# A change to a kernel

A Trainium2 kernel in raw Bass. Each change is traced through the code before it is run; then its result is given, and at the end why.

## The inputs

From the reference program:

~~~python
kernel_name = 'mk_recurrent_d1_jaxref_r8_341a5f'
_drawn_inputs = setup_inputs
def setup_inputs(seed: int=0):
    np.random.seed(seed)
    _w = jnp.asarray
    def _L0_attn_setup():
        import jax, jax.numpy as jnp
        import numpy as np
        import math
        B, S, DM = (1, 256, 512)
        H, HKV, HD = (32, 8, 128)
        EPS = 1e-06
        NEG_INF = -1e+30
        def _alibi_slopes(n_heads: int) -> np.ndarray:
            start = 2 ** (-2 ** (-(math.log2(n_heads) - 3)))
            return np.array([start * start ** i for i in range(n_heads)], dtype=np.float32)
        def _rmsnorm(t, w):
            tf = t.astype(jnp.float32)
            inv = jax.lax.rsqrt(jnp.mean(tf * tf, axis=-1, keepdims=True) + EPS)
            return (tf * inv * w).astype(t.dtype)
        key = jax.random.key(seed)
        ks = jax.random.split(key, 5)
        std = 0.02
        return {'x': jax.random.normal(ks[0], (B, S, DM), dtype=jnp.float32), 'Wq': jax.random.normal(ks[1], (H * HD, DM), dtype=jnp.float32) * std, 'Wk': jax.random.normal(ks[2], (HKV * HD, DM), dtype=jnp.float32) * std, 'Wv': jax.random.normal(ks[3], (HKV * HD, DM), dtype=jnp.float32) * std, 'Wo': jax.random.normal(ks[4], (H * HD, DM), dtype=jnp.float32).T * (std / math.sqrt(2 * 32)), 'q_norm_w': jnp.ones((HD,), dtype=jnp.float32), 'k_norm_w': jnp.ones((HD,), dtype=jnp.float32)}
    _L0_attn_in = _L0_attn_setup()
    def _L0_ffn_setup():
        import jax, jax.numpy as jnp
        import numpy as np
        B, S, H, I = (4, 256, 512, 1376)
        key = jax.random.key(seed)
        k0, k1, k2, k3 = jax.random.split(key, 4)
        scale = 0.02
        return {'x': jax.random.normal(k0, (B, S, H), dtype=jnp.float32), 'w_gate': jax.random.normal(k1, (I, H), dtype=jnp.float32) * scale, 'w_up': jax.random.normal(k2, (I, H), dtype=jnp.float32) * scale, 'w_down': jax.random.normal(k3, (H, I), dtype=jnp.float32) * scale}
    _L0_ffn_in = _L0_ffn_setup()
    _d = {'L0_attn_x': _L0_attn_in['x'], 'L0_attn_Wq': _L0_attn_in['Wq'], 'L0_attn_Wk': _L0_attn_in['Wk'], 'L0_attn_Wv': _L0_attn_in['Wv'], 'L0_attn_Wo': _L0_attn_in['Wo'], 'L0_attn_q_norm_w': _L0_attn_in['q_norm_w'], 'L0_attn_k_norm_w': _L0_attn_in['k_norm_w'], 'L0_ffn_w_gate': _L0_ffn_in['w_gate'], 'L0_ffn_w_up': _L0_ffn_in['w_up'], 'L0_ffn_w_down': _L0_ffn_in['w_down']}
    _x0 = _d['L0_attn_x']
    _d['L0_attn_x'] = jax.random.normal(jax.random.fold_in(jax.random.key(seed), 1), (2, 1024, 512), dtype=_x0.dtype)
    del _x0
    return _d
def setup_inputs(seed=0):
    import zlib
    import numpy as np
    out = dict(_drawn_inputs(seed))
    spreads = {'L0_attn_q_norm_w': (1.0, 0.6), 'L0_attn_k_norm_w': (1.0, 0.6)}
    factors = {'L0_attn_Wq': 8.0,
     'L0_attn_Wk': 8.0,
     'L0_attn_Wv': 8.0,
     'L0_attn_Wo': 8.0,
     'L0_ffn_w_gate': 8.0,
     'L0_ffn_w_up': 8.0,
     'L0_ffn_w_down': 8.0}
    for name, (base, spread) in spreads.items():
        noise = np.random.default_rng([zlib.crc32(name.encode()), seed]).standard_normal(out[name].shape)
        drawn = base * np.exp(spread * noise) if base else spread * noise
        out[name] = jnp.asarray(drawn.astype(out[name].dtype))
    for name, factor in factors.items():
        out[name] = (out[name] * factor).astype(out[name].dtype)
    return out
~~~

## The kernel

This version passes the check below. Parts that the changes do not touch are left out, as marked.

~~~python
from contextlib import ExitStack
import numpy as np
import concourse.bass as bass
from concourse import mybir
F32 = mybir.dt.float32
F32R = mybir.dt.float32r
I32 = mybir.dt.int32
ALU = mybir.AluOpType
ACT = mybir.ActivationFunctionType
AX = mybir.AxisListType
P = 128
B, S, D = 2, 1024, 512
TILES = S // P
DC = D // P
H, HKV = 32, 8
G = H // HKV
UNITS = HKV
INNER = 1376
FC = -(-INNER // P)
HALVES = 2
CHUNKS = HALVES * FC
CHAINS = UNITS * TILES + HALVES
HT = TILES // HALVES
BANK = 512
KV = 2 * P
NW = D + KV
NGU = 2 * DC * P
NCH = NGU + D
NQK = (G + 1) * P
VBUFS = 4
GATES = 3
MASK = 2.0 ** 110
LN_EPS, RMS_EPS = 1e-5, 1e-6
RSQRT_SEED, RSQRT_C0, RSQRT_C1 = float(0x5F1FFFF9), 0.703952253 * 2.38924456, 0.703952253
CHAIN = 11
HEAD_CHUNKS = [-(-(i + 1) * P // BANK) for i in range(TILES)]
SCORE_AT = [G * sum(HEAD_CHUNKS[:i]) for i in range(TILES + 1)]
SCORES = SCORE_AT[TILES]
TURNS = TILES * (TILES + 1) // 2
BEFORE = [TILES] + list(range(1, TILES))
RING_PER_STEP = 2
TURN_AT = [sum(BEFORE[1:i + 1]) - BEFORE[i] for i in range(TILES)] + [TURNS - TILES]
RBANKS = 3
RING = TURNS + RING_PER_STEP * TILES
RING_AT = [RING_PER_STEP - TILES]
# ... lines 46 to 48 left out
SKIPS = [RING_AT[2], RING_AT[5]]
RING_BANK = [(r + sum(r >= skip for skip in SKIPS)) % RBANKS for r in range(RING)]
assert (RING + len(SKIPS)) % RBANKS == 0
SLOTS = 4
LAG = 2
def ring_bank(r):
    return RING_BANK[r % RING]
def last_use(r):
    return next(q for q in range(r - 1, r - 2 * RBANKS, -1) if ring_bank(q) == ring_bank(r))
def shape_of_step(i, first):
    chunks = G * HEAD_CHUNKS[i] if i < TILES else 0
    turns = 0 if first and i == 0 else TILES if i == TILES else BEFORE[i]
    return chunks, turns, max(chunks, turns + LAG if turns else 0)
def build(nc, x, w_qkv, w_o, w_ffn, q_norm, k_norm, rel, slopes, inv_slopes, ident_in, out):
    ctx = ExitStack()
    with ctx:
        def sb(name, shape, dt=F32):
            return ctx.enter_context(nc.sbuf_tensor(name, shape, dt))
        def psum(name, shape):
            return ctx.enter_context(nc.psum_tensor(name, shape, F32))
        def sem(name):
            return ctx.enter_context(nc.semaphore(name))
# ... lines 71 to 79 left out
        probs = [sb("probs0", [P, G, S - P]), sb("probs1", [P, G, S])]
        pT_hi, pT_lo = sb("pT_hi", [P, SLOTS, G * P], F32R), sb("pT_lo", [P, SLOTS, G * P], F32R)
        attT_hi, attT_lo = sb("attT_hi", [P, G * P], F32R), sb("attT_lo", [P, G * P], F32R)
        natural = sb("natural", [P, 3 * NQK])
        qk = [natural[:, k * NQK:(k + 1) * NQK] for k in range(2)]
        qk_sq = natural[:, 2 * NQK:3 * NQK]
        v_nat = sb("v_nat", [P, VBUFS, P])
        rel_sb, ident = sb("rel_sb", [P, S]), sb("ident", [P, P])
        slope, inv_slope = sb("slope", [P, G]), sb("inv_slope", [P, G + 1])
        norm_w, wcol = sb("norm_w", [P, 2]), sb("wcol", [P, 1])
        low_min = sb("low_min", [P, 2, G, 2])
        row_sum, rec = sb("row_sum", [P, 2, G]), sb("rec", [P, G])
        sq_sum, rq = sb("sq_sum", [P, G + 1]), sb("rq", [P, G + 1])
        rs_x, rs_a, rs_y, rs_z = [sb(name, [P, TILES + G + 1]) for name in ("rs_x", "rs_a", "rs_y", "rs_z")]
        stats, mv = sb("stats", [P, TILES, 6]), sb("mv", [P, TILES, 2])
        w_raw = qkv_raw[:, :, :].rearrange("p c n -> p (c n)")
        f_raw = [w_raw[:, k * NCH:(k + 1) * NCH] for k in range(2)]
        gu_hi, gu_lo = [[w[:, k * NGU:(k + 1) * NGU] for k in range(2)] for w in (kv_hi, kv_lo)]
        d_hi, d_lo = [[w[:, k, :] for k in range(2)] for w in (qT_hi, qT_lo)]
        probs0 = probs[0][:, :, :].rearrange("p g n -> p (g n)")
        f_silu = [probs0[:, k * BANK:(k + 1) * BANK] for k in range(2)]
        f_prod = [probs0[:, (2 + k) * BANK:(3 + k) * BANK] for k in range(2)]
        f_gate = [probs0[:, (4 + k) * BANK:(5 + k) * BANK] for k in range(GATES)]
        x_again = o_raw[:, :].rearrange("p (t d) -> p t d", d=D)
        xn = probs[1][:, :, :].rearrange("p g n -> p (g n)").rearrange("p (t d) -> p t d", d=D)
        qkv_ps = psum("qkv_ps", [P, 2 * BANK])
        score_ps = psum("score_ps", [P, 2, BANK])
        ring_ps = psum("ring_ps", [P, RBANKS, BANK])
        out_ps = psum("out_ps", [P, BANK])
        gate_ps = [score_ps[:, k, :] for k in range(2)]
        up_ps = [qkv_ps[:, k * BANK:(k + 1) * BANK] for k in range(2)]
        down_ps = [ring_ps[:, k, :] for k in range(RBANKS)] + [out_ps[:, :]]
        xT_ps = gate_ps + up_ps + down_ps
        first_ps = score_ps[:, :, :].rearrange("p a n -> p (a n)")
        assert HT == len(down_ps)
        ident_loaded, rel_in, w_in = sem("ident_loaded"), sem("rel_in"), sem("w_in")
        x_in = [sem("x_in0"), sem("x_in1")]
        x_again_in = sem("x_again_in")
        qkv_in, o_in, slope_in, inv_in = sem("qkv_in"), sem("o_in"), sem("slope_in"), sem("inv_in")
        f_in = [sem("f_in0"), sem("f_in1")]
        stats_done, mv_done = sem("stats_done"), sem("mv_done")
        xn_done, xT_turned, xT_high, xT_low = sem("xn_done"), sem("xT_turned"), sem("xT_high"), sem("xT_low")
        y_free, y_zero = sem("y_free"), sem("y_zero")
        w_high, w_split, o_high = sem("w_high"), sem("w_split"), sem("o_high")
        o_split = sem("o_split")
        projected, squared, summed, rq_done = sem("projected"), sem("squared"), sem("summed"), sem("rq_done")
        qk_done, v_staged, v_high, v_split = sem("qk_done"), sem("v_staged"), sem("v_high"), sem("v_split")
        scored, biased, exped = sem("scored"), sem("biased"), sem("exped")
        ring_full, ring_high, ring_lowd = sem("ring_full"), sem("ring_high"), sem("ring_lowd")
        weighed, rec_done, divided = sem("weighed"), sem("rec_done"), sem("divided")
        att_high, att_split = sem("att_high"), sem("att_split")
        out_proj, y_added = sem("out_proj"), sem("y_added")
        pool_chain, pool_side, x_rs_done = sem("pool_chain"), sem("pool_side"), sem("x_rs_done")
        f_gu_high, f_d_high = sem("f_gu_high"), sem("f_d_high")
        f_gu_split, f_d_split = sem("f_gu_split"), sem("f_d_split")
        f_gu_done, f_silu_done, f_prod_done = sem("f_gu_done"), sem("f_silu_done"), sem("f_prod_done")
        f_high, f_low, f_down = sem("f_high"), sem("f_low"), sem("f_down")
        gate_done, gated, out_ready, stored = sem("gate_done"), sem("gated"), sem("out_ready"), sem("stored")
        wcol_done = sem("wcol_done")
        sp_passed = sem("sp_passed")
        block = ctx.enter_context(nc.Block())
        def units(b, body):
            for g in range(UNITS):
                body(b * UNITS + g, g == 0, g == UNITS - 1)
        def feed(body):
            for c in range(CHUNKS):
                body(c, c % 2, c // FC)
        o_parts = [slice(k * 2 * D, (k + 1) * 2 * D) for k in range(2)]
        def tile(U, i):
            return U * TILES + i + 1
        @block.sync
        def _(sp):
            def alone(sem, value):
                sp.wait_ge(sem, value)
                sp.sem_inc(sp_passed, 1)
            def load_unit(g):
                sp.dma_start(qkv_raw[:, :, :].rearrange("p c n -> p (c n)"),
                             w_qkv[bass.ds(g, 1), :, :].rearrange("a p n -> p (a n)")).then_inc(qkv_in, 16)
            def load_o(g):
                sp.dma_start(o_raw[:, :], w_o[bass.ds(g, 1), :, :].rearrange("a p n -> p (a n)")).then_inc(o_in, 16)
            def load_inv(g):
                sp.dma_start(inv_slope[:, :], inv_slopes[bass.ds(g, 1), :, :].rearrange("a p n -> p (a n)")).then_inc(inv_in, 16)
            def load_slope(g):
                sp.dma_start(slope[:, :], slopes[bass.ds(g, 1), :, :].rearrange("a p n -> p (a n)")).then_inc(slope_in, 16)
            def load_x(to, row, half, sem):
                sp.dma_start(to, x[bass.ds(row, 1), half * BANK:(half + 1) * BANK, :].rearrange("a (t p) d -> p (a t) d", p=P)
                             ).then_inc(sem, 16)
            load_x(xn[:, 0:HT, :], 0, 0, x_in[0])
            sp.dma_start(ident[:, :], ident_in).then_inc(ident_loaded, 16)
            sp.dma_start(norm_w[:, 0:1], q_norm).then_inc(w_in, 16)
            sp.dma_start(norm_w[:, 1:2], k_norm).then_inc(w_in, 16)
# ... lines 171 to 177 left out
            for b in range(B):
                for g in range(UNITS - 1):
                    U = b * UNITS + g
# ... lines 181 to 183 left out
                    load_o(g + 1)
                    alone(rq_done, (U + 1) * TILES)
                    load_inv(g + 1)
                    alone(biased, (U + 1) * SCORES)
                    load_slope(g + 1)
                U = b * UNITS + UNITS - 1
# ... lines 190 to 194 left out
                if b + 1 < B:
                    alone(rq_done, (U + 1) * TILES)
                    load_inv(0)
                    alone(w_split, (U + 2) * DC)
# ... lines 199 to 212 left out
                def store(half):
                    for m in range(half * HT, (half + 1) * HT):
                        alone(out_ready, b * TILES + m + 1)
                        sp.dma_start(out[bass.ds(b, 1), m * P:(m + 1) * P, :].rearrange("a p d -> p (a d)"),
                                     y[:, m, :]).then_inc(stored, 16)
# ... lines 218 to 226 left out
        def _(pe):
            def ring_free(U, r, first):
                q = last_use(r)
                if not (first and q < 0):
                    pe.wait_ge(ring_lowd, U * RING + q + 1)
            def project(U, i, acc, early):
                if not early:
                    pe.wait_ge(qk_done, tile(U, i) - 1)
                    pe.wait_ge(v_staged, tile(U, i) - 1)
                for c in range(DC):
                    if i == 0:
                        pe.wait_ge(w_split, U * DC + c + 1)
                    for xT, w in ((xT_hi, qkv_hi), (xT_hi, qkv_lo), (xT_lo, qkv_hi)):
                        a = xT[:, c, i * P:(i + 1) * P]
                        go, end = c == 0 and xT is xT_hi and w is qkv_hi, c == DC - 1 and xT is xT_lo
                        pe.matmul(acc[:, 0:BANK], a, w[:, c, 0:D], start=go, stop=end)
                        mm = pe.matmul(acc[:, BANK:BANK + KV], a, w[:, c, D:NW], start=go, stop=end)
                mm.then_inc(projected, 1)
            def turn_q(U, i, r, first, t):
                ring_free(U, r, first)
                pe.wait_ge(qk_done, t)
                for h in range(G):
                    tr = pe.transpose(ring_ps[:, ring_bank(r), h * P:(h + 1) * P], qk[i % 2][:, h * P:(h + 1) * P], ident[:, :])
                tr.then_inc(ring_full, 1)
            def turn_k(U, i, r, first):
                ring_free(U, r, first)
                pe.transpose(ring_ps[:, ring_bank(r), 0:P], qk[i % 2][:, G * P:NQK], ident[:, :]).then_inc(ring_full, 1)
# ... lines 254 to 266 left out
            def turn_probs(U, i, j, first):
                r, p = RING_AT[i] + j, (i - 1) % TILES
                ring_free(U, r, first)
                for h in range(G):
                    if j == 0:
                        pe.wait_ge(divided, (U * TILES + i - 1) * G + h + 1)
                    tr = pe.transpose(ring_ps[:, ring_bank(r), h * P:(h + 1) * P],
                                      probs[p % 2][:, h, j * P:(j + 1) * P], ident[:, :])
                tr.then_inc(ring_full, 1)
            def weigh(U, i, j, turns, first):
                if j == 0:
                    pe.wait_ge(v_split, U * TILES + i)
                    if not (first and i < 2):
                        pe.wait_ge(y_added, U * TILES + i - 1)
                pe.wait_ge(ring_lowd, U * RING + RING_AT[i] + j + 1)
                slot = (TURN_AT[i] + j) % SLOTS
                for v, pt in ((v_hi, pT_hi), (v_hi, pT_lo), (v_lo, pT_hi)):
                    mm = pe.matmul(out_ps[:, :], v[:, j * P:(j + 1) * P], pt[:, slot, :],
                                   start=(j == 0 and v is v_hi and pt is pT_hi),
                                   stop=(j == turns - 1 and v is v_lo))
                mm.then_inc(weighed, 1)
            def out_project(U, i, heads=range(G)):
                if heads[0] == 0:
                    pe.wait_ge(att_split, U * TILES + i - 1)
                for h in heads:
                    if i == 2 and h % 2 == 0:
                        pe.wait_ge(o_split, 2 * U + h // 2 + 1)
                    for a, w in ((attT_hi, o_hi), (attT_hi, o_lo), (attT_lo, o_hi)):
                        mm = pe.matmul(out_ps[:, :], a[:, h * P:(h + 1) * P], w[:, h * D:(h + 1) * D],
                                       start=(h == 0 and a is attT_hi and w is o_hi),
                                       stop=(h == G - 1 and a is attT_lo))
                if heads[-1] == G - 1:
                    mm.then_inc(out_proj, 1)
            def step(U, i, first, last):
                ahead = not (last and i >= TILES - 1)
                if first and i == 0:
                    for k in range(G):
                        scores(U, 0, k, True)
                    pe.wait_ge(biased, U * SCORES + G)
                    project(U, 2, first_ps, True)
                    turn_q(U, 1, RING_AT[0] + BEFORE[0], True, tile(U, 1))
                    turn_k(U, 1, RING_AT[0] + BEFORE[0] + 1, True)
                    project(U, 3, qkv_ps, True)
                    return
                if first and i == 1:
                    pe.wait_ge(qk_done, tile(U, 2))
                    pe.wait_ge(v_staged, tile(U, 2))
                elif not (last and i >= TILES - 2):
                    project(U + (i + 2) // TILES, (i + 2) % TILES, qkv_ps, False)
                late = last and TILES - 2 <= i <= TILES
                spread = i == 1 and not first
                if spread:
# ... lines 319 to 341 left out
            def turn_x(row, t):
                pe.wait_ge(xn_done, row * TILES + t + 1)
                for c in range(DC):
                    tr = pe.transpose(xT_ps[t][:, c * P:(c + 1) * P], xn[:, t, c * P:(c + 1) * P], ident[:, :])
                tr.then_inc(xT_turned, 1)
            for t in range(HT):
                turn_x(0, t)
            for b in range(B):
                def gate_up(c, k, half):
                    n = b * CHUNKS + c
                    pe.wait_ge(f_gu_split, n + 1)
                    if c not in (0, 1):
                        pe.wait_ge(f_prod_done, n - 1)
                    for part, acc in ((0, gate_ps[k]), (1, up_ps[k])):
                        for d in range(DC):
                            for w, xT in ((gu_hi, xT_hi), (gu_hi, xT_lo), (gu_lo, xT_hi)):
                                at = (part * DC + d) * P
                                mm = pe.matmul(acc, w[k][:, at:at + P], xT[:, d, half * BANK:(half + 1) * BANK],
                                               start=(d == 0 and w is gu_hi and xT is xT_hi),
                                               stop=(d == DC - 1 and w is gu_lo))
# ... lines 362 to 364 left out
                    pe.wait_ge(f_d_split, n + 1)
                    pe.wait_ge(f_low, n + 1)
                    if c == 0:
                        pe.wait_ge(y_added, (b + 1) * UNITS * TILES)
                    if c == FC:
                        pe.wait_ge(gate_done, b * TILES + HT)
                    for t in range(HT):
                        for a, w in ((pT_hi, d_hi), (pT_hi, d_lo), (pT_lo, d_hi)):
                            mm = pe.matmul(down_ps[t], a[:, k, t * P:(t + 1) * P], w[k],
                                           start=(c in (0, FC) and a is pT_hi and w is d_hi),
                                           stop=(c in (FC - 1, CHUNKS - 1) and a is pT_lo))
                        mm.then_inc(f_down, 1)
                def chunk(c, k, half):
                    if c == 0:
                        return
                    gate_up(c, k, half)
                    down(c - 1, 1 - k)
                    if c == CHUNKS - 1:
                        if b + 1 < B:
                            pe.wait_ge(f_prod_done, (b + 1) * CHUNKS)
                            for t in range(HT):
                                turn_x(b + 1, t)
                        down(c, k)
                def unit(U, first, last):
                    if first:
                        pe.wait_ge(xT_low, b * TILES + 2)
                        project(U, 0, first_ps, True)
                        for i in range(HT, TILES):
                            turn_x(b, i)
                        pe.wait_ge(xT_low, b * TILES + HT)
                        project(U, 1, qkv_ps, True)
                        pe.wait_ge(xT_low, b * TILES + TILES)
                        turn_q(U, 0, 0, True, tile(U, 0))
                        turn_k(U, 0, 1, True)
                    for i in range(TILES + 2 if last else TILES):
                        if i == TILES + 1:
                            gate_up(0, 0, 0)
                        step(U, i, first, last)
                units(b, unit)
                feed(chunk)
        @block.scalar
        def _(act):
            def square(acc, t, first):
                act.wait_ge(projected, t)
                if not first:
                    act.wait_ge(summed, t - 1)
                act.activation(qk_sq, acc[:, 0:(G + 1) * P], ACT.Square).then_inc(squared, 1)
            def stage_v(acc, i, t, early):
                if not early:
                    act.wait_ge(v_split, t - VBUFS)
                act.activation(v_nat[:, i % VBUFS, :], acc[:, BANK + P:BANK + KV], ACT.Copy).then_inc(v_staged, 1)
            def high_q(U, i, r):
                act.wait_ge(ring_full, U * RING + r + 1)
                act.activation(qT_hi[:, i % 2, :], ring_ps[:, ring_bank(r), :],
                               ACT.Copy, scale=wcol[:, 0:1]).then_inc(ring_high, 1)
            def high_k(U, i, r):
                act.wait_ge(ring_full, U * RING + r + 1)
                act.activation(kT_hi[:, i * P:(i + 1) * P], ring_ps[:, ring_bank(r), 0:P], ACT.Copy).then_inc(ring_high, 1)
            def exp(U, i, h):
                act.wait_ge(biased, U * SCORES + SCORE_AT[i] + (h + 1) * HEAD_CHUNKS[i])
                row = probs[i % 2][:, h, 0:(i + 1) * P]
                act.activation(row, row, ACT.Exp, scale=-1.0, bias=low_min[:, i % 2, h, HEAD_CHUNKS[i] - 1:HEAD_CHUNKS[i]],
                               accum_out=row_sum[:, i % 2, h:h + 1]).then_inc(exped, 1)
            def high_probs(U, i, j, first):
                r, n = RING_AT[i] + j, TURN_AT[i] + j
                act.wait_ge(ring_full, U * RING + r + 1)
                if not (first and n < SLOTS):
                    act.wait_ge(weighed, U * TURNS + n - SLOTS + 1)
                act.activation(pT_hi[:, n % SLOTS, :], ring_ps[:, ring_bank(r), :], ACT.Copy).then_inc(ring_high, 1)
            def high_att(U, i):
                act.wait_ge(weighed, U * TURNS + (TURN_AT[i] if i <= TILES else TURNS))
                act.activation(attT_hi[:, :], out_ps[:, :], ACT.Copy).then_inc(att_high, 1)
            def high_o(U, part, used):
                if part == 0:
                    act.wait_ge(o_in, (U + 1) * 16)
                    if used:
                        act.wait_ge(out_proj, U * TILES)
                act.activation(o_hi[:, o_parts[part]], o_raw[:, o_parts[part]], ACT.Copy).then_inc(o_high, 1)
            def high_w(U, c):
                act.activation(qkv_hi[:, c, :], qkv_raw[:, c, :], ACT.Copy).then_inc(w_high, 1)
            act.wait_ge(qkv_in, 16)
            for c in range(DC):
                high_w(0, c)
            act.wait_ge(wcol_done, 1)
            def high_x(row, t):
                act.wait_ge(xT_turned, row * TILES + t + 1)
                act.activation(xT_hi[:, :, t * P:(t + 1) * P],
                               xT_ps[t].rearrange("p (c n) -> p c n", c=DC), ACT.Copy).then_inc(xT_high, 1)
            for t in range(HT):
                high_x(0, t)
            for b in range(B):
                def high_gate_up(c, k):
                    n = b * CHUNKS + c
                    act.wait_ge(f_in[k], (b * (CHUNKS // 2) + c // 2 + 1) * 16)
                    if c == 0:
                        act.wait_ge(biased, (b + 1) * UNITS * SCORES)
                    elif c == 1:
                        act.wait_ge(weighed, (b + 1) * UNITS * TURNS)
                    else:
                        act.wait_ge(f_gu_done, n - 1)
                    act.activation(gu_hi[k], f_raw[k][:, 0:NGU], ACT.Copy).then_inc(f_gu_high, 1)
                def high_down(c, k):
                    n = b * CHUNKS + c
                    if c not in (0, 1):
                        act.wait_ge(f_down, (n - 1) * HT)
                    act.activation(d_hi[k], f_raw[k][:, NGU:NCH], ACT.Copy).then_inc(f_d_high, 1)
                def step(U, i, first, last):
                    ahead = not (last and i >= TILES - 1)
                    if first and i == 0:
                        for h in range(G):
                            exp(U, 0, h)
                        high_q(U, 1, RING_AT[0] + BEFORE[0])
                        high_k(U, 1, RING_AT[0] + BEFORE[0] + 1)
                        square(first_ps, tile(U, 2), False)
                        stage_v(first_ps, 2, tile(U, 2), True)
                        high_o(U, 0, False)
                        high_o(U, 1, False)
                        square(qkv_ps, tile(U, 3), False)
                        stage_v(qkv_ps, 3, tile(U, 3), True)
                        return
                    if not (first and i < 2):
                        high_att(U, i)
                    if i > TILES:
                        high_gate_up(1, 1)
                        high_down(1, 1)
                        return
                    if not (last and i >= TILES - 2) and not (first and i == 1):
                        square(qkv_ps, tile(U, i + 2), False)
                        stage_v(qkv_ps, (i + 2) % TILES, tile(U, i + 2), False)
                    chunks, turns, slots = shape_of_step(i, first)
                    for k in range(slots + 1):
# ... lines 496 to 502 left out
                        if k < 2 and i == 1 and not first:
                            high_o(U, k, True)
                        if i == TILES - 3 and k < DC and U + 1 < B * UNITS:
                            if k == 0:
                                act.wait_ge(qkv_in, (U + 2) * 16)
                                act.wait_ge(projected, tile(U, TILES - 1))
                            high_w(U + 1, k)
                        if i == TILES and k == LAG + 1:
                            high_gate_up(0, 0)
                            high_down(0, 0)
                def unit(U, first, last):
                    if first:
                        square(first_ps, tile(U, 0), True)
                        stage_v(first_ps, 0, tile(U, 0), True)
                        for t in range(HT, TILES):
                            high_x(b, t)
                        square(qkv_ps, tile(U, 1), False)
                        stage_v(qkv_ps, 1, tile(U, 1), True)
                        high_q(U, 0, 0)
                        high_k(U, 0, 1)
                    for i in range(TILES + 2 if last else TILES):
                        step(U, i, first, last)
                def chunk(c, k, half):
                    n = b * CHUNKS + c
                    act.wait_ge(f_gu_done, n + 1)
                    act.activation(f_silu[k], gate_ps[k], ACT.Silu).then_inc(f_silu_done, 1)
                    act.wait_ge(f_prod_done, n + 1)
                    if c not in (0, 1):
                        act.wait_ge(f_down, (n - 1) * HT)
                    act.activation(pT_hi[:, k, :], f_prod[k], ACT.Copy).then_inc(f_high, 1)
                    if c not in (0, CHUNKS - 1):
                        high_down(c + 1, 1 - k)
                    if c not in (CHUNKS - 2, CHUNKS - 1):
                        high_gate_up(c + 2, k)
                    if c == CHUNKS - 1 and b + 1 < B:
                        for t in range(HT):
                            high_x(b + 1, t)
                    if c in (FC, CHUNKS - 1):
                        for t in range(HT):
                            m = (0 if c == FC else HT) + t
                            act.wait_ge(f_down, (b * CHUNKS + (m // HT + 1) * FC - 1) * HT + t + 1)
                            if m >= GATES:
                                act.wait_ge(gated, b * TILES + m - GATES + 1)
                            act.activation(f_gate[m % GATES], down_ps[t], ACT.Silu).then_inc(gate_done, 1)
                units(b, unit)
                feed(chunk)
        @block.vector
        def _(dve):
            def sum_squares(t, first):
                dve.wait_ge(squared, t)
                if not first:
                    dve.wait_ge(rq_done, t - 1)
                dve.tensor_reduce(sq_sum[:, :], qk_sq.rearrange("p (g n) -> p g n", g=G + 1),
                                  AX.X, ALU.add).then_inc(summed, 1)
            def scale_qk(acc, i, t):
                dve.wait_ge(rq_done, t)
                dve.wait_ge(v_staged, t)
                dve.tensor_tensor(out=qk[i % 2].rearrange("p (g n) -> p g n", g=G + 1),
                                  in0=acc[:, 0:(G + 1) * P].rearrange("p (g n) -> p g n", g=G + 1),
                                  in1=rq[:, :].unsqueeze(2).to_broadcast([P, G + 1, P]), op=ALU.mult).then_inc(qk_done, 1)
            def low_q(U, i, r):
                dve.wait_ge(ring_high, U * RING + r + 1)
                dve.scalar_tensor_tensor(out=qT_lo[:, i % 2, :], in0=ring_ps[:, ring_bank(r), :],
                                         scalar=wcol[:, 0:1], in1=qT_hi[:, i % 2, :].bitcast(F32),
                                         op0=ALU.mult, op1=ALU.subtract).then_inc(ring_lowd, 1)
            def low_k(U, i, r):
                dve.wait_ge(ring_high, U * RING + r + 1)
                dve.tensor_tensor(out=kT_lo[:, i * P:(i + 1) * P], in0=ring_ps[:, ring_bank(r), 0:P],
                                  in1=kT_hi[:, i * P:(i + 1) * P].bitcast(F32), op=ALU.subtract).then_inc(ring_lowd, 1)
            def bias(U, i, k):
                n = SCORE_AT[i] + k
                h, part = k // HEAD_CHUNKS[i], k % HEAD_CHUNKS[i]
                lo, hi = part * BANK, min((part + 1) * BANK, (i + 1) * P)
                if k == 0 and i == 0:
                    dve.wait_ge(slope_in, (U + 1) * 16)
                if part:
                    dve.wait_ge(biased, U * SCORES + n)
                dve.wait_ge(scored, U * SCORES + n + 1)
                at = S - (i + 1) * P + lo
                dve.tensor_tensor_reduce(
                    out=probs[i % 2][:, h, lo:hi], in0=score_ps[:, n % 2, 0:hi - lo], in1=rel_sb[:, at:at + hi - lo],
                    scale=slope[:, h:h + 1], scalar=low_min[:, i % 2, h, 0:1] if part else 3.0e38,
                    op0=ALU.add, op1=ALU.min, accum_out=low_min[:, i % 2, h, part:part + 1]).then_inc(biased, 1)
            def low_probs(U, i, j):
                r, n = RING_AT[i] + j, TURN_AT[i] + j
                dve.wait_ge(ring_high, U * RING + r + 1)
                dve.tensor_tensor(out=pT_lo[:, n % SLOTS, :], in0=ring_ps[:, ring_bank(r), :],
                                  in1=pT_hi[:, n % SLOTS, :].bitcast(F32), op=ALU.subtract).then_inc(ring_lowd, 1)
            def divide(U, i):
                dve.wait_ge(exped, (U * TILES + i + 1) * G)
                dve.reciprocal(rec[:, :], row_sum[:, i % 2, :]).then_inc(rec_done, 1)
                dve.wait_ge(rec_done, U * TILES + i + 1)
                for h in range(G):
                    row = probs[i % 2][:, h, 0:(i + 1) * P]
                    dve.tensor_scalar(row, row, rec[:, h:h + 1], None, ALU.mult).then_inc(divided, 1)
            def low_att(U, i):
                dve.wait_ge(att_high, U * TILES + i - 1)
                dve.tensor_tensor(out=attT_lo[:, :], in0=out_ps[:, :], in1=attT_hi[:, :].bitcast(F32),
                                  op=ALU.subtract).then_inc(att_split, 1)
            def add_y(U, i, copy):
                p = (i - 2) % TILES
                dve.wait_ge(out_proj, U * TILES + i - 1)
                if copy:
                    dve.tensor_copy(y[:, p, :], out_ps[:, :]).then_inc(y_added, 1)
                else:
                    dve.tensor_tensor(out=y[:, p, :], in0=out_ps[:, :], in1=y[:, p, :], op=ALU.add).then_inc(y_added, 1)
            def row_stats(row):
                for half in range(HALVES):
                    dve.wait_ge(x_in[half], (row + 1) * 16)
                    for t in range(half * HT, (half + 1) * HT):
                        dve.bn_stats(stats[:, t, :], xn[:, t, :]).then_inc(stats_done, 1)
                    dve.wait_ge(stats_done, row * TILES + (half + 1) * HT)
                    for t in range(half * HT, (half + 1) * HT):
                        dve.bn_aggr(mv[:, t, :], stats[:, t, :]).then_inc(mv_done, 1)
            def normalise_x(row, half):
                dve.wait_ge(x_rs_done, row * HALVES + half + 1)
                for t in range(half * HT, (half + 1) * HT):
                    dve.tensor_scalar(xn[:, t, :], xn[:, t, :], mv[:, t, 0:1], rs_y[:, t:t + 1],
                                      ALU.subtract, ALU.mult).then_inc(xn_done, 1)
            row_stats(0)
            dve.wait_ge(w_in, 32)
            dve.scalar_tensor_tensor(out=wcol[:, :], in0=norm_w[:, 0:1], scalar=float(P) ** -0.5, in1=norm_w[:, 1:2],
                                     op0=ALU.mult, op1=ALU.mult).then_inc(wcol_done, 1)
            dve.wait_ge(wcol_done, 1)
            def low_x(row, t):
                dve.wait_ge(xT_high, row * TILES + t + 1)
                dve.tensor_tensor(out=xT_lo[:, :, t * P:(t + 1) * P],
                                  in0=xT_ps[t].rearrange("p (c n) -> p c n", c=DC),
                                  in1=xT_hi[:, :, t * P:(t + 1) * P].bitcast(F32), op=ALU.subtract).then_inc(xT_low, 1)
            normalise_x(0, 0)
            for c in range(DC // 2):
                dve.wait_ge(w_high, c + 1)
                dve.tensor_tensor(out=qkv_lo[:, c, :], in0=qkv_raw[:, c, :], in1=qkv_hi[:, c, :].bitcast(F32),
                                  op=ALU.subtract).then_inc(w_split, 1)
            for t in range(HT):
                low_x(0, t)
            dve.wait_ge(rel_in, 16)
            for b in range(B):
                def step(U, i, first, last):
                    ahead = not (last and i >= TILES - 1)
                    if first and i == 0:
                        for k in range(G):
                            bias(U, 0, k)
                        scale_qk(qkv_ps, 1, tile(U, 1))
                        low_q(U, 1, RING_AT[0] + BEFORE[0])
                        low_k(U, 1, RING_AT[0] + BEFORE[0] + 1)
                        sum_squares(tile(U, 2), False)
                        scale_qk(first_ps, 0, tile(U, 2))
                        sum_squares(tile(U, 3), False)
                        return
                    if not (first and i < 2):
                        low_att(U, i)
                    if i <= TILES and not (first and i == 0):
                        divide(U - (i == 0), (i - 1) % TILES)
                    if not (last and i >= TILES - 2) and not (first and i == 1):
                        sum_squares(tile(U, i + 2), False)
                    late = last and TILES - 2 <= i <= TILES
                    spread = i == 1 and not first
                    if not (first and i < 2) and not late and not spread:
                        if first and i == 2:
                            dve.wait_ge(y_free, b + 1)
                            dve.memset(y[:, TILES - 2:TILES, :], 0.0).then_inc(y_zero, 1)
                            dve.wait_ge(y_zero, b + 1)
                        add_y(U, i, first)
                    if i > TILES:
                        return
                    chunks, turns, slots = shape_of_step(i, first)
                    for k in range(slots):
                        if k < chunks and not (late and k == 1):
                            bias(U, i, k)
                        if late and k == 0:
                            if chunks:
                                bias(U, i, 1)
                            add_y(U, i, False)
                        if k < turns:
                            low_probs(U, i, k)
                        if spread and k == 1:
                            add_y(U, i, False)
                        if k == 2 and not (last and i >= TILES - 2):
                            scale_qk(qkv_ps, (i + 2) % TILES, tile(U, i + 2))
                        if ahead and turns and k == turns + 1:
                            low_q(U, (i + 1) % TILES, RING_AT[i] + BEFORE[i])
                            low_k(U, (i + 1) % TILES, RING_AT[i] + BEFORE[i] + 1)
                def unit(U, first, last):
                    if first:
                        normalise_x(b, 1)
                        sum_squares(tile(U, 0), True)
                        for t in range(HT, TILES):
                            low_x(b, t)
                        scale_qk(first_ps, 0, tile(U, 0))
                        sum_squares(tile(U, 1), False)
                        low_q(U, 0, 0)
                        low_k(U, 0, 1)
                    for i in range(TILES + 2 if last else TILES):
                        step(U, i, first, last)
                units(b, unit)
                def chunk(c, k, half):
                    n = b * CHUNKS + c
                    dve.wait_ge(f_silu_done, n + 1)
                    if c not in (0, 1):
                        dve.wait_ge(f_high, n - 1)
                    dve.tensor_tensor(out=f_prod[k], in0=up_ps[k], in1=f_silu[k], op=ALU.mult).then_inc(f_prod_done, 1)
                    dve.wait_ge(f_high, n + 1)
                    dve.tensor_tensor(out=pT_lo[:, k, :], in0=f_prod[k], in1=pT_hi[:, k, :].bitcast(F32),
                                      op=ALU.subtract).then_inc(f_low, 1)
                    if c == FC + 2 and b + 1 < B:
                        row_stats(b + 1)
                    if c == CHUNKS - 2 and b + 1 < B:
                        normalise_x(b + 1, 0)
                    if c == CHUNKS - 1 and b + 1 < B:
                        for t in range(HT):
                            low_x(b + 1, t)
                    for m in {FC: (0, 1), FC + 1: (2, 3), CHUNKS - 1: range(HT, TILES)}.get(c, ()):
                        dve.wait_ge(gate_done, b * TILES + m + 1)
                        dve.tensor_tensor(out=y[:, m, :], in0=y[:, m, :], in1=f_gate[m % GATES], op=ALU.mult).then_inc(gated, 1)
                        if m % HT == 0:
                            dve.wait_ge(x_again_in, (b * HALVES + m // HT + 1) * 16)
                        dve.wait_ge(gated, b * TILES + m + 1)
                        dve.tensor_tensor(out=y[:, m, :], in0=y[:, m, :], in1=x_again[:, m % HT, :], op=ALU.add).then_inc(out_ready, 1)
                feed(chunk)
        @block.gpsimd
        def _(pool):
            def chained(ins, done, count):
                ins.then_inc(pool_chain, 1)
                pool.wait_ge(pool_chain, done + count)
            def rsqrt(src, at, mul, add, factor, out, out_done, done):
                xx, aa, yy, zz = rs_x[:, at], rs_a[:, at], rs_y[:, at], rs_z[:, at]
                chained(pool.tensor_scalar(xx, src, mul, add, ALU.mult, ALU.add), done, 1)
                chained(pool.tensor_scalar(yy.bitcast(I32), xx.bitcast(I32), -0.5, RSQRT_SEED, ALU.mult, ALU.add), done, 2)
                chained(pool.tensor_tensor(out=aa, in0=yy, in1=yy, op=ALU.mult), done, 3)
                chained(pool.tensor_tensor(out=aa, in0=aa, in1=xx, op=ALU.mult), done, 4)
                chained(pool.tensor_scalar(aa, aa, -RSQRT_C1, RSQRT_C0, ALU.mult, ALU.add), done, 5)
                chained(pool.tensor_tensor(out=yy, in0=aa, in1=yy, op=ALU.mult), done, 6)
                chained(pool.tensor_tensor(out=aa, in0=yy, in1=yy, op=ALU.mult), done, 7)
                if factor is not None:
                    pool.tensor_tensor(out=zz, in0=yy, in1=factor, op=ALU.mult).then_inc(pool_side, 1)
                chained(pool.tensor_tensor(out=aa, in0=aa, in1=xx, op=ALU.mult), done, 8)
                chained(pool.tensor_scalar(xx, aa, 0.375, -1.25, ALU.mult, ALU.add), done, 9)
                chained(pool.tensor_tensor(out=aa, in0=aa, in1=xx, op=ALU.mult), done, 10)
                chained(pool.tensor_scalar(aa, aa, 1.0, 1.875, ALU.mult, ALU.add), done, 11)
                if factor is not None:
                    pool.wait_ge(pool_side, out_done)
                    pool.tensor_tensor(out=out, in0=aa, in1=zz, op=ALU.mult).then_inc(rq_done, 1)
                else:
                    pool.tensor_tensor(out=out, in0=aa, in1=yy, op=ALU.mult).then_inc(x_rs_done, 1)
            def split(hi, lo, src, high, high_count, done):
                pool.tensor_copy(hi, src).then_inc(high, 1)
                pool.wait_ge(high, high_count)
                pool.tensor_tensor(out=lo, in0=src, in1=hi.bitcast(F32), op=ALU.subtract).then_inc(done, 1)
            def low_w(U, chunks=range(DC)):
                for c in chunks:
                    pool.wait_ge(w_high, U * DC + c + 1)
                    pool.tensor_tensor(out=qkv_lo[:, c, :], in0=qkv_raw[:, c, :], in1=qkv_hi[:, c, :].bitcast(F32),
                                       op=ALU.subtract).then_inc(w_split, 1)
            def low_o(U):
                for k, part in enumerate(o_parts):
                    pool.wait_ge(o_high, 2 * U + k + 1)
                    pool.tensor_tensor(out=o_lo[:, part], in0=o_raw[:, part], in1=o_hi[:, part].bitcast(F32),
                                       op=ALU.subtract).then_inc(o_split, 1)
            def x_norms(row, half):
                at = slice(half * HT, (half + 1) * HT)
                pool.wait_ge(mv_done, row * TILES + (half + 1) * HT)
                rsqrt(mv[:, at, 1], at, 1.0, LN_EPS, None, rs_y[:, at], row * HALVES + half + 1, (row * CHAINS + half) * CHAIN)
# ... lines 766 to 769 left out
            for b in range(B):
                def low_gate_up(c, k):
                    pool.wait_ge(f_gu_high, b * CHUNKS + c + 1)
                    pool.tensor_tensor(out=gu_lo[k], in0=f_raw[k][:, 0:NGU], in1=gu_hi[k].bitcast(F32),
                                       op=ALU.subtract).then_inc(f_gu_split, 1)
                def low_down(c, k):
                    pool.wait_ge(f_d_high, b * CHUNKS + c + 1)
                    pool.tensor_tensor(out=d_lo[k], in0=f_raw[k][:, NGU:NCH], in1=d_hi[k].bitcast(F32),
                                       op=ALU.subtract).then_inc(f_d_split, 1)
                def norms(U, i):
                    t = tile(U, i)
                    if i % TILES == 0:
                        pool.wait_ge(inv_in, (U + 1 + i // TILES) * 16)
                    pool.wait_ge(summed, t)
                    rsqrt(sq_sum[:, :], slice(TILES, TILES + G + 1), 1.0 / P, RMS_EPS, inv_slope[:, :], rq[:, :], t,
                          ((b + 1) * HALVES + t - 1) * CHAIN)
                def split_v(U, i, first):
                    if i == 0 and not first:
                        pool.wait_ge(weighed, U * TURNS)
                    pool.wait_ge(v_staged, tile(U, i))
                    split(v_hi[:, i * P:(i + 1) * P], v_lo[:, i * P:(i + 1) * P], v_nat[:, i % VBUFS, :], v_high, tile(U, i), v_split)
                def step(U, i, first, last):
                    if i >= TILES:
                        low_gate_up(i - TILES, i - TILES)
                    if i == TILES:
                        low_down(0, 0)
                    if not (last and i >= TILES - 2):
                        norms(U, i + 2)
                    if i == 1:
# ... lines 799 to 801 left out
                    if i < TILES:
                        split_v(U, i, first)
                def unit(U, first, last):
                    if first:
                        norms(U, 0)
                        norms(U, 1)
                    for i in range(TILES + 2 if last else TILES):
                        step(U, i, first, last)
                def chunk(c, k, half):
                    if c in (0, 1):
                        return
                    low_down(c - 1, 1 - k)
                    low_gate_up(c, k)
                    if c == CHUNKS - 2 and b + 1 < B:
                        x_norms(b + 1, 0)
                    if c == CHUNKS - 1:
                        low_down(c, k)
                        if b + 1 < B:
                            x_norms(b + 1, 1)
                units(b, unit)
                feed(chunk)
_INS = ["x", "w_qkv", "w_o", "w_ffn", "q_norm", "k_norm", "rel", "slopes", "inv_slopes", "ident"]
def kernel(L0_attn_x, L0_attn_Wq, L0_attn_Wk, L0_attn_Wv, L0_attn_Wo, L0_attn_q_norm_w, L0_attn_k_norm_w,
# ... lines 825 to 827 left out
    def by_chunk(w, parts, n):
        return np.asarray(w).reshape(parts, n, DC, P).transpose(0, 3, 2, 1).reshape(parts, P, DC * n)
    def padded(w):
        full = np.zeros((FC * P, D), np.float32)
        full[:INNER] = np.asarray(w)
        return full
# ... lines 834 to 851 left out
    }
    nc = bacc.Bacc("TRN2", target_bir_lowering=False, num_devices=1)
    args, feed = [], {}
    for name in _INS:
        a = np.ascontiguousarray(arrays[name])
        feed[f"{name}_dram"] = a
        args.append(nc.dram_tensor(f"{name}_dram", a.shape, mybir.dt.from_np(a.dtype), kind="ExternalInput").ap())
    out = nc.dram_tensor("out_dram", (B, S, D), F32, kind="ExternalOutput").ap()
# ... lines 860 to 863 left out
~~~

## The check

Each version is built for the chip and then run in the instruction-level simulator with its race detector on. The run must end, and the outputs must be finite and agree with the reference within bounds. A version can fail by a data race, a semaphore race, a deadlock, NaN or inf, wrong values, a read of memory that it has not written, or a refusal by the build. The simulator fills memory that was never written with NaN and refuses most reads of bytes that still belong to an earlier tile. The race detector takes semaphore waits and drains, with what follows from them, as order. Queue order serves between TensorE's matmuls and transposes, except in the row-tile case below; on another engine it does not order a compute instruction's write after an earlier compute instruction's read, whatever the distance. It also counts as data races, when nothing orders them, two engines on one PSUM bank and 32-partition quadrant, reads included; two matmuls from different row tiles of one tiling mode into one bank and quadrant; and two Pool instructions in which different Q7 cores both read or both write the same 16 partitions, the cores being counted from each operand's start partition. A wait on an engine's compute instruction covers its earlier compute instructions. Most reads of SBUF or PSUM bytes last written under another tensor's name are refused, padding included.

## Change 1, to the kernel above

~~~diff
--- before.py
+++ after.py
@@ -122,7 +122,7 @@
         y_free, y_zero = sem("y_free"), sem("y_zero")
         w_high, w_split, o_high = sem("w_high"), sem("w_split"), sem("o_high")
         o_split = sem("o_split")
-        projected, squared, summed, rq_done = sem("projected"), sem("squared"), sem("summed"), sem("rq_done")
+        projected, summed, rq_done = sem("projected"), sem("summed"), sem("rq_done")
         qk_done, v_staged, v_high, v_split = sem("qk_done"), sem("v_staged"), sem("v_high"), sem("v_split")
         scored, biased, exped = sem("scored"), sem("biased"), sem("exped")
         ring_full, ring_high, ring_lowd = sem("ring_full"), sem("ring_high"), sem("ring_lowd")
@@ -407,8 +407,11 @@
             def square(acc, t, first):
                 act.wait_ge(projected, t)
                 if not first:
-                    act.wait_ge(summed, t - 1)
-                act.activation(qk_sq, acc[:, 0:(G + 1) * P], ACT.Square).then_inc(squared, 1)
+                    act.wait_ge(rq_done, t - 1)
+                for h in range(G + 1):
+                    ins = act.activation(qk_sq[:, h * P:(h + 1) * P], acc[:, h * P:(h + 1) * P], ACT.Square,
+                                         accum_out=sq_sum[:, h:h + 1])
+                ins.then_inc(summed, 1)
             def stage_v(acc, i, t, early):
                 if not early:
                     act.wait_ge(v_split, t - VBUFS)
@@ -548,12 +551,6 @@
                 feed(chunk)
         @block.vector
         def _(dve):
-            def sum_squares(t, first):
-                dve.wait_ge(squared, t)
-                if not first:
-                    dve.wait_ge(rq_done, t - 1)
-                dve.tensor_reduce(sq_sum[:, :], qk_sq.rearrange("p (g n) -> p g n", g=G + 1),
-                                  AX.X, ALU.add).then_inc(summed, 1)
             def scale_qk(acc, i, t):
                 dve.wait_ge(rq_done, t)
                 dve.wait_ge(v_staged, t)
@@ -646,16 +643,12 @@
                         scale_qk(qkv_ps, 1, tile(U, 1))
                         low_q(U, 1, RING_AT[0] + BEFORE[0])
                         low_k(U, 1, RING_AT[0] + BEFORE[0] + 1)
-                        sum_squares(tile(U, 2), False)
                         scale_qk(first_ps, 0, tile(U, 2))
-                        sum_squares(tile(U, 3), False)
                         return
                     if not (first and i < 2):
                         low_att(U, i)
                     if i <= TILES and not (first and i == 0):
                         divide(U - (i == 0), (i - 1) % TILES)
-                    if not (last and i >= TILES - 2) and not (first and i == 1):
-                        sum_squares(tile(U, i + 2), False)
                     late = last and TILES - 2 <= i <= TILES
                     spread = i == 1 and not first
                     if not (first and i < 2) and not late and not spread:
@@ -686,11 +679,9 @@
                 def unit(U, first, last):
                     if first:
                         normalise_x(b, 1)
-                        sum_squares(tile(U, 0), True)
                         for t in range(HT, TILES):
                             low_x(b, t)
                         scale_qk(first_ps, 0, tile(U, 0))
-                        sum_squares(tile(U, 1), False)
                         low_q(U, 0, 0)
                         low_k(U, 0, 1)
                     for i in range(TILES + 2 if last else TILES):
~~~

### Trace

1. The diff, hunk by hunk.
 - Semaphores: `squared` goes; `projected`, `summed`, `rq_done` stay.
 - ACT `square`: the wait `summed, t - 1` becomes `rq_done, t - 1`. One Square over 640 columns becomes G + 1 = 5 Squares over 128 columns each, writing `qk_sq` and `sq_sum[:, h:h + 1]`. The last one increments `summed`.
 - DVE: `sum_squares` is deleted, with its waits `squared, t` and `rq_done, t - 1`.
 - DVE `step`, first and i == 0: the calls for tiles 2 and 3 go.
 - DVE `step`, general: the call for `tile(U, i + 2)` goes.
 - DVE `unit`, first: the calls for tiles 0 and 1 go.

2. Operands. The source `acc[:, h * P:(h + 1) * P]` lies in PSUM: h = 0..3 cover columns 0..511 of the first bank, and h = 4 covers 512..639 of the second. No slice crosses a bank. The destination and the [P, 1] accumulator are fp32 SBUF. `exp` already uses `accum_out` on this engine. The Trainium skill's "ScalarE activation tables" page says that the accumulator output adds the fp32 results along the free dimension. Does it start afresh for each instruction? `exp` fills `row_sum` with no clearing before it and its reciprocal is correct in the passing version, so the value is overwritten. Each column receives its head's sum of squares, as the reduce gave.

3. Is every byte of `sq_sum` written before Pool reads it? Five columns, h = 0..4, are written. `ins.then_inc(summed, 1)` sits on the fifth, and a wait on it covers the four before. `norms` has `pool.wait_ge(summed, t)` ahead of its first read. The count stays one per tile, so `summed` reaches t at tile t.

4. Reuse of `sq_sum` and `qk_sq`. Pool reads `sq_sum` in the first instruction of `rsqrt`, and the last one increments `rq_done`. ACT's wait `rq_done, t - 1` therefore orders tile t's writes after the read for t - 1. It also implies `summed` at t - 1, hence the earlier `qk_sq` writes. With first=True at U = 8, t = 65, there is no such wait. Does anything order it after tile 64? In the preceding unit, ACT's `high_q` for i = 7 waits on `ring_full` from `turn_q`, which waits `qk_done`, which follows `rq_done` = 64. That closes it.

5. Can the moved wait deadlock? For projections with early=False, PE already waits `qk_done, tile - 1`, and `scale_qk` for that tile waited `rq_done`. So `projected, t` already implies the new wait. The early tiles are 0 to 3 of a row's first unit. Tile 1 waits `rq_done` = 1, which Pool's `norms(U, 0)` gives from tile 0's `summed`. Tile 2 waits for 2, from `norms(U, 1)`. Tile 3 waits for 3, given by `norms(U, 2)` at the head of Pool's step 0, before its `split_v`. None needs a later ACT instruction. No cycle appears in the printed lines.

6. PSUM sharing between ACT and DVE. `scale_qk(acc, i, t)` waits `v_staged, t`, and `stage_v` follows `square` on ACT, so DVE reads those two banks only after ACT's five Squares. The reuse of `qkv_ps` by the early tile 3 follows `turn_q(U, 1, ...)`, whose wait is `qk_done, tile(U, 1)`. Splitting the Square changes nothing there.

7. What went with the removed DVE block? Besides the two written waits, the position of `summed` on the DVE queue is gone. Pool's `norms` for tile t + 1 waited on a DVE increment standing after `scale_qk` of tile t in the deleted calls' places: `scale_qk(first_ps, 0, tile(U, 0))` and then `sum_squares(tile(U, 1), False)`. `scale_qk` reads `rq[:, :]` and Pool's `rsqrt` writes `rq[:, :]`. Is Pool's overwrite of `rq` still held behind that read?

8. A middle trip, U = 0, tile 4, t = 5. PE projects it with early=False, so it waits `qk_done` = 4. ACT waits `projected` = 5, increments `summed` to 5, and Pool writes `rq` after that. The read for tile 3 is ordered by `qk_done`. The other non-early tiles, up to the last, have the same link.

9. First unit, tile 1, t = 2. The chain that leads to Pool's write is as follows.
 - PE: `project(U, 0, first_ps, True)`, `turn_x` for 4..7, `wait_ge(xT_low, b * TILES + HT)` = 4, `project(U, 1, qkv_ps, True)`, which gives `projected` = 2. early=True skips the `qk_done` wait.
 - ACT: `square` and `stage_v` for tile 0, `high_x` for 4..7 (waiting `xT_turned`), then `square(qkv_ps, tile(U, 1), False)` waiting `projected` = 2 and `rq_done` = 1, which gives `summed` = 2.
 - Pool: `norms(U, 1)` waits `summed` = 2 and runs the chain; its last instruction writes `rq`. `pool_chain` and `pool_side` are Pool's own increments, and `inv_in` is not waited on because 1 % 8 is not 0.
 
 On DVE, `low_x` for 4..7 comes first, then `scale_qk(first_ps, 0, tile(U, 0))` waiting `rq_done` >= 1 and `v_staged` >= 1, reading `rq`, and incrementing `qk_done` to 1.

10. Is there any path from that `scale_qk` to Pool's second `rq` write? Its own increment is `qk_done`. The first PE waiter is `turn_q(U, 0, 0, True, tile(U, 0))`, issued after `project(U, 1, ...)`. ACT's `high_q(U, 0, 0)` waits on that turn and comes after `square` of tile 1. PE's `xT_low` value of 4 covers DVE only up to `low_x` of t = 3, ahead of the read. The wait for `xT_low` = 8 stands after the second projection. Pool waits on no DVE increment there. No lines of `project` are omitted, and the waits that matter are shown. No path exists, so the DVE read of `rq` and the Pool write of `rq` are unordered. A late DVE would even scale tile 0 with tile 1's factors.

11. The remaining early pairs. Tile 1 to tile 2: ACT runs `high_q(U, 1, ...)` before `square` of tile 2, and that turn waited `qk_done` = 2, so it is ordered. Tile 2 to tile 3: PE's `project(U, 3, qkv_ps, True)` follows turns that wait on `qk_done` only up to 2, and in `ring_free` on `ring_lowd` only up to DVE's `low_q(U, 0, 0)`. ACT's `square` of tile 3 waits `projected` = 4 and `rq_done` = 3. DVE's `scale_qk(first_ps, 0, tile(U, 2))` signals `qk_done` = 3, for which PE first waits in step 1. This pair is unordered as well, and both recur at U = 8.

12. Weighing. Operands, counts, `sq_sum` reuse and waits hold, and no cycle shows. The missing edge from `scale_qk` to the next `rq` write depends on no timing: the detector goes by waits, so it should be flagged already at tiles 0 and 1 of the first unit. Wrong values would be only a possible later result. The forecast is a data race on `rq` between DVE and Pool.

Verdict before the run: it fails with a data race (chance of passing: 4 in 100).

### Result

The version failed with a data race.

~~~text
RaceCondition: Single-core race (core 0)
WRITE(rq) without proper synchronization with prior op READ(rq) which is DVE instruction #36, but this WRITE is only synchronized with DVE instructions through #31.
Prior Instruction I-22906 : DVE TensorTensor wait:S[v_staged]>=1 out=[dt.float32@natural_set:[[1920, 128], [1, 640]]] in=[dt.float32@score_ps_set:[[1024, 128], [1, 640]], dt.float32@rq_set:[[5, 128], [1, 5], [0, 128]]] op=AluOpType.mult  update:S[qk_done]++1
Current Instruction I-28611 :  PL TensorTensor wait:S[pool_side]>=2 out=[dt.float32@rq_set:[[5, 128], [1, 5]]] in=[dt.float32@rs_a_set+8:[[13, 128], [1, 5]], dt.float32@rs_z_set+8:[[13, 128], [1, 5]]] op=AluOpType.mult  update:S[rq_done]++1
~~~

## Trying a fix

Step 10 found this fault: DVE #36, `scale_qk` at `v_staged` >= 1, reads `rq`; Pool's write at `pool_side` >= 2 knows DVE only through #31. Pool needs `qk_done` at t - 1; a wait in `norms` supplies it for every tile, including step 11's pairs.

~~~diff
--- before.py
+++ after.py
@@ -773,4 +773,6 @@
                         pool.wait_ge(inv_in, (U + 1 + i // TILES) * 16)
                     pool.wait_ge(summed, t)
+                    if t > 1:
+                        pool.wait_ge(qk_done, t - 1)
                     rsqrt(sq_sum[:, :], slice(TILES, TILES + G + 1), 1.0 / P, RMS_EPS, inv_slope[:, :], rq[:, :], t,
                           ((b + 1) * HALVES + t - 1) * CHAIN)
~~~

Each `rq` overwrite now follows the completed `scale_qk` of the previous tile, at row boundaries too. The risk is a deadlock in the early tiles: `norms` for tile 3 waits for `qk_done` = 3, whose `scale_qk` needs only `rq_done` = 3 and `v_staged` = 3, both available by then. The old DVE order gave the same dependency. A lost ordering in left-out lines remains a smaller risk, so passing is likely. Chance of passing: 88 in 100.

The patched version passed the check.

The pass confirms that `qk_done` in `norms` orders the reported pair; the patched version was not run on a chip. It cures the fault and keeps the Squares with their accumulator on ACT. For the early pairs that nothing else ordered, it holds back all of `rsqrt`, though only its last write touches `rq`. The forecast's "needs only `rq_done` = 3 and `v_staged` = 3" is false: that `scale_qk` also stands behind DVE's `bias`, `low_q` and `low_k` waits.

## Why change 1 failed

The deciding rule is the check's: only semaphore waits and drains, with what follows from them, order one engine against another, and a wait on an engine's compute instruction covers its earlier compute instructions. Before the change, that cover made DVE's `summed` increment carry the preceding `scale_qk` read to Pool. The Trainium skill's architecture page likewise calls unsynchronised concurrent access a real hazard, so a chip could scale tile 0 by wrong factors.

The trace in hindsight. The forecast was right. Step 10 decided it, resting on the chain in step 9. The message names exactly that pair.

Step 4's closing of t = 65 relied on the `turn_q` and `high_q` calls for i = 7, whose call sites lie in left-out lines. The printed lines order it as well: ACT waits for `projected` = 65, PE's projection for it waits for `xT_low` = 10, and that DVE increment stands behind the `scale_qk` that waited for `rq_done` = 64.

Step 11's second pair, tile 2 to tile 3, and the recurrence at U = 8 were not reported, since the run stopped first. In the patched version Pool's wait covers them too, with t - 1 = 3 for that second pair in the first unit. Its pass also agrees with steps 2 and 3 on the accumulator.

To carry over. When a reduction moves to another engine and its completion increment moves with it, list the reads and writes that stood before the old increment on the old queue. Check that some chain of waits, kept or new, still covers each one that matters: here the consumer of the shared result (`qk_done`), not only its producer (`rq_done`).
